# A change to a kernel

A Trainium2 kernel in raw Bass. Each change is traced through the code before it is run; then its result is given, and at the end why.

## The inputs

From the reference program:

~~~python
kernel_name = 'mk_gnn_preln_d2_gnn_r8_69fad7'
~~~

The reference program's inputs, by name, type and shape:

~~~text
x: float32 [6250, 256]
src: int32 [100000]
dst: int32 [100000]
edge_attr_16: float32 [100000, 16]
L0_gnn_W_rel: float32 [256, 512]
L0_gnn_b_rel: float32 [512]
L0_gnn_W_root: float32 [256, 512]
L0_gnn_W_ih: float32 [2048, 512]
L0_gnn_W_hh: float32 [2048, 512]
L0_gnn_b_ih: float32 [2048]
L0_gnn_b_hh: float32 [2048]
L0_gnn_W_fc: float32 [512, 256]
L0_gnn_b_fc: float32 [256]
L1_gnn_W_l: float32 [256, 256]
L1_gnn_b_l: float32 [256]
L1_gnn_W_r: float32 [256, 256]
L1_gnn_b_r: float32 [256]
L1_gnn_W_e: float32 [256, 16]
L1_gnn_att: float32 [4, 64]
L1_gnn_bias: float32 [256]
~~~

## The kernel

This version passes the check below. Parts that the changes do not touch are left out, as marked.

~~~python
from contextlib import ExitStack
import numpy as np
import concourse.bass as bass
from concourse import mybir
F32 = mybir.dt.float32
I32 = mybir.dt.int32
F32R = mybir.dt.float32r
ALU = mybir.AluOpType
ACT = mybir.ActivationFunctionType
AX = mybir.AxisListType
N_NODES, N_EDGES = 6250, 100000
D, DH = 256, 512
# ... lines 13 to 15 left out
TILES = -(-N_NODES // TN)
N_PAD = TILES * TN
LAST_BASE = N_PAD - TN
KT = 13
STEP_E = KT * 128
STEPS_MAX = TILES + (N_EDGES - TILES) // STEP_E
TABLE = 128
TABLE_PAD = TABLE + 8
ROUNDS = -(-N_EDGES // STEP_E)
E_PAD = N_EDGES + STEP_E
# ... lines 26 to 31 left out
QS = [range(0, 4), range(4, 8), range(8, 12), range(12, 13)]
NQ = len(QS)
P5 = 125
LAST_MAX = 2 * -(-STEPS_MAX // 4) - 1
assert STEPS_MAX <= TABLE and 2 * LAST_MAX + 6 <= TABLE_PAD and NQ == 4 and N_NODES % (5 * P5) == 0 and N_EDGES % P5 == 0
class Count:
    def __init__(self):
        self.n = 0
# ... lines 40 to 46 stand in the diff
            return ctx.enter_context(nc.sbuf_tensor(name, shape, dt))
        def sem(name):
            return ctx.enter_context(nc.semaphore(name))
        def stage_sem(scope, name, engine):
            q = scope.enter_context(nc.semaphore(name))
            to_start.append((engine, q))
            return q
        to_start = []
        def start(eng, engine):
            for of, q in list(to_start):
                if of == engine:
                    eng.sem_inc(q, 1)
                    to_start.remove((of, q))
        h_rows = nc.dram_tensor("h_rows", [N_PAD, D], F32).ap()
        xl_rows = nc.dram_tensor("xl_rows", [N_PAD, D], F32).ap()
        node_rec = nc.dram_tensor("node_rec", [N_PAD, RECW], F32).ap()
        step_list = nc.dram_tensor("step_list", [TABLE, 2], I32).ap()
        bk = [ctx.enter_context(nc.psum_tensor(f"bank{i}", [128, 512], F32)) for i in range(8)]
        weT = sb("weT", [ED, D])
        bout = sb("bout", [128, D])
        attc = sb("attc", [128, 2, HEADS])
        ident = sb("ident", [128, 128])
        ones = sb("ones", [128, 128])
        iota_n = sb("iota_n", [128, 128])
        iota_p = sb("iota_p", [128, 1])
        table = sb("table", [1, TABLE_PAD * 2], I32)
        n_pairs = sb("n_pairs", [1, 2], I32)
        baseT = sb("baseT", [128, TABLE_PAD])
        keepT = sb("keepT", [128, TABLE_PAD])
# ... lines 76 to 83 stand in the diff
        small = sb("small", [128, 64])
        stats = [sb(f"stats{s}", [128, 12]) for s in range(2)]
        early = ctx.enter_context(ExitStack())
        def early_sb(name, shape):
            return early.enter_context(nc.sbuf_tensor(name, shape, F32))
        wrr = early_sb("wrr", [128, 4, DH])
        wih = early_sb("wih", [128, NJ, 3 * DH])
# ... lines 91 to 98 left out
        attb = early_sb("attb", [128, D])
        setup_in = sem("setup_in")
        setup_c = sem("setup_c")
        dst_in = sem("dst_in")
        setup_t = sem("setup_t")
        counts_ps = sem("counts_ps")
        table_out = sem("table_out")
# ... lines 106 to 111 stand in the diff
        setup_v = sem("setup_v")
        passed = sem("passed")
        er_in = [sem(f"er_in{s}") for s in range(2)]
        gathered = [sem(f"gathered{s}") for s in range(2)]
        with ExitStack() as sc:
            def tmp(name, shape, dt=F32):
                return sc.enter_context(nc.sbuf_tensor(name, shape, dt))
            dsti = tmp("dsti", [P5, N_EDGES // P5], I32)
            dstf = tmp("dstf", [P5, N_EDGES // P5])
# ... lines 121 to 126 stand in the diff
            over = tmp("over", [128, TILES, ROUNDS])
            rnd = tmp("rnd", [128, TILES])
            cum = tmp("cum", [128, TILES])
            zero = tmp("zero", [128, TILES])
            cmp = tmp("cmp", [128, TILES])
            sel = tmp("sel", [128, TILES])
            col = tmp("col", [128, 12])
            step2 = tmp("step2", [128, 2], I32)
            diag = tmp("diag", [128, 2, 128])
            xt = [tmp(f"xt{s}", [P5, 5, D]) for s in range(2)]
            xh = [tmp(f"xh{s}", [P5, 5, D]) for s in range(2)]
            x5 = x[0:N_NODES, :].rearrange("(i p j) c -> i p (j c)", p=P5, j=5)
            h5 = h_rows[0:N_NODES, :].rearrange("(i p j) c -> i p (j c)", p=P5, j=5)
            LN_T = N_NODES // (5 * P5)
# ... lines 141 to 147 stand in the diff
                         (wih[:, :, :], w_ihT.rearrange("(k p) n -> p k n", p=128)),
                         (wfc[:, :, :], w_fc.rearrange("(k p) n -> p k n", p=128)),
                         (wlr[:, :, :], w_lr.rearrange("(k p) n -> p k n", p=128)),
                         (weT[:, :], w_eT), (brel[:, :], b_rel), (bg1[:, :], b_ih), (bg2[:, :], b_hh),
                         (bfc[:, :], b_fc.partition_broadcast(128)), (blr[:, 0:D], b_l.partition_broadcast(128)),
                         (blr[:, D:2 * D], b_r.partition_broadcast(128)), (bout[:, :], bias.partition_broadcast(128)),
                         (attb[:, :], att.partition_broadcast(128))]
# ... lines 155 to 157 left out
                sp.dma_start(h_rows[N_NODES:N_PAD, :], padding[:, :]).then_inc(setup_in, 16)
                for h in range(HEADS):
                    sp.dma_start(attc[64 * (h % 2):64 * (h % 2) + 64, h // 2, h:h + 1],
                                 att[HD * h:HD * h + HD].rearrange("(c a) -> c a", a=1)).then_inc(setup_in, 16)
                for i in range(LN_T):
                    s = i % 2
                    sp.wait_ge(ln_v, i + 1)
                    sp.dma_start(h5[i], xh[s][:, :, :].rearrange("p j c -> p (j c)")).then_inc(ln_out[s], 16)
                    if i + 2 < LN_T:
                        sp.dma_start(xt[s][:, :, :].rearrange("p j c -> p (j c)"), x5[i + 2]).then_inc(ln_in[s], 16)
# ... lines 168 to 170 left out
                sp.dma_start(table[:, 0:2 * TABLE], step_list.rearrange("(a n) c -> a (n c)", a=1)).then_inc(table_in, 16)
                sp.wait_ge(table_in, 16)
                sp.wait_ge(setup_in, 16 * 18)
                for s in range(2):
                    sp.wait_ge(ln_out[s], 16 * (LN_T // 2))
            @block.gpsimd
            def _(pool):
                pool.memset(small[:, :], 0.0).then_inc(setup_c, 1)
                pool.memset(ident[:, :], 0.0).then_inc(setup_c, 1)
                pool.memset(ones[:, :], 1.0).then_inc(setup_c, 1)
                pool.memset(idx_all[:, :], 0).then_inc(setup_c, 1)
                pool.memset(attc[:, :, :], 0.0).then_inc(setup_c, 1)
                pool.memset(eri[0][:, :], 0).then_inc(setup_c, 1)
                pool.memset(eri[1][:, :], 0).then_inc(setup_c, 1)
                pool.memset(padding[:, :], 0.0).then_inc(setup_c, 1)
                pool.memset(table[:, :], 0).then_inc(setup_c, 1)
# ... lines 187 to 192 left out
                pool.iota(thr[:, :], pattern=[[STEP_E, ROUNDS]], base=STEP_E, channel_multiplier=0,
                          allow_small_or_imprecise_dtypes=True).then_inc(setup_c, 1)
                pool.wait_ge(setup_c, 14)
                pool.affine_select(out=ident[:, :], in_=ident[:, :], compare_op=ALU.not_equal, fill=1.0,
                                   base=0, pattern=[[-1, 128]], channel_multiplier=1).then_inc(setup_c, 1)
            @block.tensor
            def _(pe):
                pe.wait_ge(setup_c, 15)
                pe.wait_ge(counts_ps, 1)
                pe.matmul(bk[0][:, 0:TILES + 1], ones[0:P5, :], part[0:P5, :], start=True, stop=True).then_inc(counts_ps, 1)
# ... lines 203 to 205 left out
            def _(v):
                signals = Count()
                v.wait_ge(dst_in, 16)
                v.wait_ge(setup_c, 15)
                v.tensor_copy(dstf[:, :], dsti[:, :]).then_inc(setup_v, 1)
                v.wait_ge(setup_v, signals.one_more())
                v.memset(part[:, 0:1], 0.0)
                for t in range(1, TILES):
                    v.tensor_scalar(junk[:, :], dstf[:, :], float(TN * t), 0.0, ALU.is_lt, ALU.add,
                                    accum_out=part[0:P5, t:t + 1]).then_inc(setup_v, 1)
                    v.wait_ge(setup_v, signals.one_more())
                v.memset(part[0:P5, TILES:TILES + 1], float(N_EDGES // P5)).then_inc(counts_ps, 1)
                for i in range(LN_T):
# ... lines 219 to 225 stand in the diff
                    v.wait_ge(setup_v, signals.one_more())
                    for j in range(5):
                        ins = v.bn_aggr(small[0:P5, 32 + 2 * j:34 + 2 * j], small[0:P5, 6 * j:6 * j + 6])
                    ins.then_inc(setup_v, 1)
                    v.wait_ge(setup_v, signals.one_more())
# ... lines 231 to 244 stand in the diff
                v.tensor_tensor(cnt[:, :], counted[:, 1:TILES + 1], counted[:, 0:TILES], ALU.subtract).then_inc(setup_v, 1)
                v.wait_ge(setup_v, signals.one_more())
                v.tensor_tensor(over[:, :, :], cnt[:, :].unsqueeze(2).broadcast_to([128, TILES, ROUNDS]),
                                thr[:, :].unsqueeze(1).broadcast_to([128, TILES, ROUNDS]), ALU.is_gt).then_inc(setup_v, 1)
                v.wait_ge(setup_v, signals.one_more())
                v.tensor_reduce(rnd[:, :], over[:, :, :], AX.X, ALU.add).then_inc(setup_v, 1)
                v.wait_ge(setup_v, signals.one_more())
                v.tensor_scalar(rnd[:, :], rnd[:, :], 1.0, None, ALU.add).then_inc(setup_v, 1)
                v.wait_ge(setup_v, signals.one_more())
                v.memset(zero[:, :], 0.0).then_inc(setup_v, 1)
                v.wait_ge(setup_v, signals.one_more())
                v.tensor_tensor_scan(cum[:, :], rnd[:, :], zero[:, :], 0.0, ALU.add, ALU.add).then_inc(setup_v, 1)
                v.wait_ge(setup_v, signals.one_more())
                v.tensor_scalar(cmp[:, :], cum[:, :], iota_p[:, 0:1], None, ALU.is_le).then_inc(setup_v, 1)
                v.wait_ge(setup_v, signals.one_more())
                v.tensor_reduce(col[:, 0:1], cmp[:, :], AX.X, ALU.add).then_inc(setup_v, 1)
                v.wait_ge(setup_v, signals.one_more())
                v.tensor_scalar(col[:, 1:2], col[:, 0:1], float(TILES - 1), None, ALU.min).then_inc(setup_v, 1)
                v.wait_ge(setup_v, signals.one_more())
                v.tensor_scalar(sel[:, :], iota_n[:, 0:TILES], col[:, 1:2], None, ALU.is_equal).then_inc(setup_v, 1)
                v.wait_ge(setup_v, signals.one_more())
                v.tensor_tensor(cmp[:, :], cum[:, :], rnd[:, :], ALU.subtract).then_inc(setup_v, 1)
                v.wait_ge(setup_v, signals.one_more())
                v.tensor_tensor(cmp[:, :], cmp[:, :], sel[:, :], ALU.mult).then_inc(setup_v, 1)
                v.wait_ge(setup_v, signals.one_more())
                v.tensor_reduce(col[:, 2:3], cmp[:, :], AX.X, ALU.add).then_inc(setup_v, 1)
                v.wait_ge(setup_v, signals.one_more())
                v.tensor_tensor(sel[:, :], sel[:, :], counted[:, 0:TILES], ALU.mult).then_inc(setup_v, 1)
                v.wait_ge(setup_v, signals.one_more())
                v.tensor_reduce(col[:, 3:4], sel[:, :], AX.X, ALU.add).then_inc(setup_v, 1)
                v.wait_ge(setup_v, signals.one_more())
                v.tensor_tensor(col[:, 4:5], iota_p[:, 0:1], col[:, 2:3], ALU.subtract).then_inc(setup_v, 1)
                v.wait_ge(setup_v, signals.one_more())
                v.tensor_scalar(col[:, 5:6], col[:, 4:5], 0.0, None, ALU.is_gt).then_inc(setup_v, 1)
                v.wait_ge(setup_v, signals.one_more())
                v.tensor_scalar(col[:, 6:7], col[:, 4:5], float(STEP_E), None, ALU.mult).then_inc(setup_v, 1)
                v.wait_ge(setup_v, signals.one_more())
                v.tensor_tensor(col[:, 6:7], col[:, 6:7], col[:, 3:4], ALU.add).then_inc(setup_v, 1)
                v.wait_ge(setup_v, signals.one_more())
                v.tensor_scalar(col[:, 6:7], col[:, 6:7], float(N_EDGES), None, ALU.min).then_inc(setup_v, 1)
                v.wait_ge(setup_v, signals.one_more())
                v.tensor_scalar(col[:, 7:8], col[:, 1:2], float(TN), None, ALU.mult).then_inc(setup_v, 1)
                v.wait_ge(setup_v, signals.one_more())
                v.tensor_copy(step2[:, :], col[:, 6:8]).then_inc(setup_v, 1)
                v.wait_ge(setup_v, signals.one_more())
                v.tensor_scalar(diag[:, 0, :], ident[:, :], col[:, 7:8], None, ALU.mult).then_inc(setup_v, 1)
                v.wait_ge(setup_v, signals.one_more())
                v.tensor_scalar(diag[:, 1, :], ident[:, :], col[:, 5:6], None, ALU.mult).then_inc(counts_ps, 1)
                v.tensor_scalar(junk[0:1, 0:64], iota_n[0:1, 0:64], 4.0, None, ALU.mult).then_inc(setup_v, 1)
                v.wait_ge(setup_v, signals.one_more())
                v.tensor_scalar(junk[0:1, 0:64], junk[0:1, 0:64], cum[0:1, TILES - 1:TILES], None, ALU.is_lt).then_inc(setup_v, 1)
                v.wait_ge(setup_v, signals.one_more())
                v.tensor_reduce(col[0:1, 8:9], junk[0:1, 0:64], AX.X, ALU.add).then_inc(setup_v, 1)
                v.wait_ge(setup_v, signals.one_more())
                v.tensor_scalar(n_pairs[:, 0:1], col[0:1, 8:9], 2.0, -1.0, ALU.mult, ALU.add).then_inc(setup_t, 1)
                v.wait_ge(counts_ps, 4)
                v.tensor_copy(baseT[:, 0:TABLE], bk[1][:, 0:128])
                v.tensor_copy(keepT[:, 0:TABLE], bk[1][:, 128:256])
                v.wait_ge(setup_in, 16 * 18)
                v.tensor_tensor(bg[:, :], bg1[:, :], bg2[:, :], ALU.add).then_inc(setup_t, 1)
            @block.scalar
            def _(act):
# ... lines 307 to 354 stand in the diff
            def dma_sem(name):
                return sc.enter_context(nc.semaphore(name))
            hin = [tmp(f"hin{s}", [TN, D]) for s in range(2)]
            xin = [tmp(f"xin{s}", [TN, D]) for s in range(2)]
            rows_hi = [tmp(f"rows_hi{s}", [128, KT, AW], F32R) for s in range(2)]
            rows_lo = [tmp(f"rows_lo{s}", [128, KT, AW], F32R) for s in range(2)]
            agg = [tmp(f"agg{s}", [TN, AW]) for s in range(2)]
# ... lines 362 to 408 left out
            def _(sp):
                start(sp, "sync")
                last_i = sp.value_load(n_pairs[0:1, 0:1], min_val=1, max_val=LAST_MAX)
                pairs = last_i + 1
                def load(i, s):
                    e0 = sp.value_load(table[0:1, bass.ds(i * 4 + 2 * s, 1)], min_val=0, max_val=N_EDGES)
                    v0 = sp.value_load(table[0:1, bass.ds(i * 4 + 2 * s + 1, 1)], min_val=0, max_val=LAST_BASE)
                    sp.dma_start(rows0[s][:, :, D:D + ED], attr[bass.ds(e0, STEP_E), :].rearrange("(k p) c -> p k c", p=128)).then_inc(loaded[s], 16)
                    sp.dma_start(hin[s][:, :], h_rows[bass.ds(v0, TN), :]).then_inc(loaded[s], 16)
                def load_x(i, s):
                    v0 = sp.value_load(table[0:1, bass.ds(i * 4 + 2 * s + 1, 1)], min_val=0, max_val=LAST_BASE)
                    sp.dma_start(xin[s][:, :], x[bass.ds(v0, TN), :]).then_inc(x_loaded[s], 16)
# ... lines 421 to 423 left out
                sp.sem_inc(stored_steps, 1)
                with sp.Fori(0, pairs) as i:
                    for s in range(2):
                        sp.wait_ge(xT_ps, i * 2 + s + 2)
                        sp.sem_inc(passed, 1)
                        load(i + 1, s)
                    for s in range(2):
                        v0 = sp.value_load(table[0:1, bass.ds(i * 4 + 2 * s + 1, 1)], min_val=0, max_val=LAST_BASE)
                        sp.wait_ge(node_out, i * 2 + s + 2)
                        sp.sem_inc(passed, 1)
                        sp.dma_start(xl_rows[bass.ds(v0, TN), :], xl[s][:, :]).then_inc(stored, 16)
                        sp.dma_start(node_rec[bass.ds(v0, TN), :], rec[s][:, :]).then_inc(stored, 16)
                        load_x(i + 1, s)
                        sp.wait_ge(stored, i * 64 + 32 * s + 32)
                        sp.sem_inc(passed, 1)
                        sp.sem_inc(stored_steps, 1)
                for s in range(2):
                    sp.wait_ge(loaded[s], pairs * 32 + 32)
                    sp.sem_inc(passed, 1)
                    sp.wait_ge(x_loaded[s], pairs * 16 + 16)
                    sp.sem_inc(passed, 1)
            @block.gpsimd
            def _(pool):
                last_i = pool.value_load(n_pairs[0:1, 0:1], min_val=1, max_val=LAST_MAX)
                pairs = last_i + 1
                with pool.Fori(0, pairs) as i:
                    for s in range(2):
                        pool.wait_ge(idx_ready, i * 2 + s + 2)
                        pool.sem_inc(passed, 1)
# ... lines 453 to 462 left out
            def _(pe):
# ... lines 464 to 474 left out
                def turn_x(i, s):
# ... lines 476 to 480 left out
                    pe.transpose(bk[s][0:ED, TN * 4:TN * 5], mean[s][:, :], ident[0:TN, 0:TN]).then_inc(xT_ps, 1)
# ... lines 482 to 540 left out
            def _(act):
# ... lines 542 to 561 left out
                def body(i, n):
                    for f in range(NJ):
                        act.wait_ge(h1_ps, i * NJ + f + 2)
                        act.activation(h1T[:, f, :], bk[2 + f % 2][:, 0:2 * TN], ACT.Relu, bias=brel[:, f:f + 1]).then_inc(h1_sb, 1)
                    for j in range(NJ):
# ... lines 567 to 570 left out
                        act.activation(gg[b][:, :], bk[4 + b][:, 256:256 + 2 * TN], ACT.Tanh, bias=bg[:, NJ + j:NJ + j + 1]).then_inc(gate_ig, 1)
# ... lines 572 to 577 left out
                    for s in range(2):
                        ins = act.activation(stats[s][0:TN, 9:10], stats[s][0:TN, 8:9], ACT.Sqrt)
                    ins.then_inc(std_sb, 1)
# ... lines 581 to 589 left out
            def _(v):
                start(v, "vector")
                last_i = v.value_load(n_pairs[0:1, 0:1], min_val=1, max_val=LAST_MAX)
                pairs = last_i + 1
                gi, gg, go, gt, gc = gate
                def indices(i, s):
                    v.tensor_copy(idx[s][:, :], idx_all[:, bass.ds(i * (4 * KT) + s * 2 * KT, KT)]).then_inc(idx_ready, 1)
                def one_hot(i, s):
                    v.wait_ge(hot, i * 4 + 2 * s + 1)
                    v.tensor_scalar(drel[:, :], idx_all[:, bass.ds(i * (4 * KT) + s * 2 * KT + KT, KT)],
                                    baseT[:, bass.ds(i * 2 + s, 1)], None, ALU.subtract).then_inc(hot, 1)
                    v.wait_ge(hot, i * 4 + 2 * s + 2)
                    v.tensor_tensor(onehot[s][:, :, 0:TN].bitcast(F32R), iota_n[:, 0:TN].unsqueeze(1).broadcast_to([128, KT, TN]),
                                    drel[:, :].unsqueeze(2).broadcast_to([128, KT, TN]), ALU.is_equal).then_inc(hot, 1)
# ... lines 604 to 612 left out
                def take_lo(i, s):
                    v.wait_ge(hi_ready, i * 2 + s + 2)
                    v.tensor_tensor(rows_lo[s][:, :, :], rows0[s][:, :, :], rows_hi[s][:, :, :], ALU.subtract).then_inc(lo_ready, 1)
                    indices(i + 1, s)
                def take_sums(i, s):
# ... lines 618 to 620 left out
                    v.scalar_tensor_tensor(out=agg[s][:, :], in0=agg[1 - s][:, :], scalar=keepT[0:TN, bass.ds(i * 2 + s, 1)],
                                           in1=bk[s][0:TN, 0:AW], op0=ALU.mult, op1=ALU.add).then_inc(agg_sb, 1)
                    v.wait_ge(agg_sb, i * 8 + 4 * s + 2)
                    v.tensor_scalar(small[0:TN, 1:2], agg[s][:, AW - 1:AW], 1.0, None, ALU.max).then_inc(agg_sb, 1)
                    v.wait_ge(agg_sb, i * 8 + 4 * s + 3)
                    v.reciprocal(small[0:TN, 0:1], small[0:TN, 1:2]).then_inc(agg_sb, 1)
                    v.wait_ge(agg_sb, i * 8 + 4 * s + 4)
                    v.tensor_scalar(mean[s][:, :], agg[s][:, D:D + ED], small[0:TN, 0:1], None, ALU.mult).then_inc(agg_sb, 1)
# ... lines 629 to 634 left out
                def body(i, n):
                    if n is not None:
                        hot_of(n)
                    for j in range(NJ):
                        b = j % 2
                        v.wait_ge(gate_ig, i * NJ + j + 2)
                        v.tensor_tensor(gc[b][:, :], gi[b][:, :], gg[b][:, :], ALU.mult).then_inc(cell, 1)
                        v.wait_ge(gate_to, i * NJ + j + 2)
                        v.tensor_tensor(lstmT[:, j, :], go[b][:, :], gt[b][:, :], ALU.mult).then_inc(lstm_sb, 1)
                        if n is not None and j in (1, 2):
                            take_lo(n, j - 1)
                    for s in range(2):
# ... lines 647 to 655 left out
                        v.sem_inc(passed, 1)
# ... lines 657 to 659 left out
                    for s in range(2):
# ... lines 661 to 663 left out
                        v.reciprocal(stats[s][0:TN, 10:11], stats[s][0:TN, 9:10]).then_inc(scale_v, 1)
                        v.wait_ge(scale_v, i * 4 + 2 * s + 2)
                        v.tensor_scalar(h2[s][:, :], x1[s][:, :], stats[s][0:TN, 6:7], stats[s][0:TN, 10:11], ALU.subtract, ALU.mult).then_inc(scale_v, 1)
# ... lines 667 to 673 left out
                    for s in range(2):
# ... lines 675 to 683 left out
                        v.scalar_tensor_tensor(out=sk[:, :], in0=ss[:, :], scalar=0.2, in1=ss[:, :], op0=ALU.mult, op1=ALU.max).then_inc(node_v, 1)
                        v.wait_ge(node_v, i * 12 + 6 * s + 6)
                        v.tensor_tensor(sk[:, :], sk[:, :], attb[0:TN, :], ALU.mult).then_inc(node_v, 1)
# ... lines 687 to 690 left out
        with ExitStack() as sc:
            def tmp(name, shape, dt=F32):
                return sc.enter_context(nc.sbuf_tensor(name, shape, dt))
            def dma_sem(name):
                return sc.enter_context(nc.semaphore(name))
            RW = 5 * KT
            dst85 = [tmp(f"dst85{s}", [RW, 128], I32) for s in range(2)]
# ... lines 698 to 738 left out
            loadedD = [dma_sem(f"loadedD{s}") for s in range(2)]
# ... lines 740 to 772 left out
            S_PS = [[bk[0], bk[1]], [bk[2], bk[3]]]
# ... lines 774 to 780 left out
            def _(sp):
                start(sp, "sync")
                last_i = sp.value_load(n_pairs[0:1, 0:1], min_val=1, max_val=LAST_MAX)
                pairs = last_i + 1
                def load_hot(i, s):
                    e0 = sp.value_load(table[0:1, bass.ds(i * 4 + 2 * s, 1)], min_val=0, max_val=N_EDGES)
                    v0 = sp.value_load(table[0:1, bass.ds(i * 4 + 2 * s + 1, 1)], min_val=0, max_val=LAST_BASE)
                    sp.dma_start(attr1[s][:, :, :], attr[bass.ds(e0, STEP_E), :].rearrange("(k p) c -> p k c", p=128)).then_inc(loadedH[s], 16)
# ... lines 789 to 796 stand in the diff
                    sp.dma_start(xo[s][:, :], xl_rows[bass.ds(v0, TN), :]).then_inc(loadedB[s], 16)
                for s in range(2):
                    for n in (TN, TN + ED):
                        sp.dma_start(xr_we[s][n:n + ED, :], w_eT).then_inc(we_in, 16)
                    load_hot(0, s)
                    load_dst(0, s)
                    load_back(0, s)
                sp.sem_inc(stored_steps1, 1)
                def renew_dst(i, s):
                    sp.wait_ge(weighted, i * 4 + 2 * s + 3)
                    sp.sem_inc(passed, 1)
                    load_dst(i + 1, s)
                def renew_hot(i, s):
                    sp.wait_ge(hot1, i * 12 + 6 * s + 7)
                    sp.sem_inc(passed, 1)
                    load_hot(i + 1, s)
                def store(i, s):
                    v0 = sp.value_load(table[0:1, bass.ds(i * 4 + 2 * s + 1, 1)], min_val=0, max_val=LAST_BASE)
                    sp.wait_ge(res_ready, i * 2 + s + 2)
                    sp.sem_inc(passed, 1)
                    sp.dma_start(out[bass.ds(v0, TN), :], res[s][:, :]).then_inc(stored1, 16)
                def stored(i, s):
                    sp.wait_ge(stored1, i * 32 + 16 * s + 16)
                    sp.sem_inc(passed, 1)
                    sp.sem_inc(stored_steps1, 1)
# ... lines 822 to 825 left out
                with sp.Fori(0, last_i) as i:
# ... lines 827 to 833 left out
                    load_back(i + 1, 1)
                    stored(i, 1)
                    renew_hot(i + 2, 0)
                for s in range(2):
                    store(last_i, s)
                    stored(last_i, s)
                sp.wait_ge(we_in, 64)
# ... lines 841 to 847 stand in the diff
                    sp.sem_inc(passed, 1)
            @block.gpsimd
            def _(pool):
                last_i = pool.value_load(n_pairs[0:1, 0:1], min_val=1, max_val=LAST_MAX)
                pairs = last_i + 1
                with pool.Fori(0, pairs, 2) as i:
                    for r in range(4):
                        pool.wait_ge(idx_ready1, i * 2 + r + 2)
                        pool.sem_inc(passed, 1)
                        for k in range(KT):
                            pool.indirect_dma_start(rows1[r][:, k, 0:D], None, xl_rows,
                                                    bass.IndirectOffsetOnAxis(ap=idx4[r][:, k:k + 1], axis=0)
# ... lines 860 to 864 left out
            def steps(eng, last_i, first, turn, last):
# ... lines 866 to 869 left out
                with eng.Fori(1, last_i, 2) as i:
# ... lines 871 to 876 left out
            def _(pe):
                start(pe, "tensor")
                last_i = pe.value_load(n_pairs[0:1, 0:1], min_val=1, max_val=LAST_MAX)
                pairs = last_i + 1
                def turn_hot(i, s, r):
                    pe.wait_ge(hot1, i * 12 + 6 * s + 7)
                    for q, ks in enumerate(QS):
                        if q >= 2:
                            pe.wait_ge(hotT_sb, i * (2 * NQ) + s * NQ + q)
                        for n, k in enumerate(ks):
                            m = pe.transpose(bk[4 + q % 2][:, 128 * n:128 * n + 128], onehot4[r][:, k, :], ident[:, :])
                        m.then_inc(hotT_ps, 1)
                def sums(i, s, r, q, halves=(0, 1)):
                    ks = QS[q]
                    e0, n = 128 * ks[0], 128 * len(ks)
# ... lines 892 to 896 left out
                    for c in halves:
                        to = S_PS[q % 2][c]
                        for m, k in enumerate(ks):
                            pe.matmul(to[:, 128 * m:128 * m + 128], rows1[r][:, k, 128 * c:128 * c + 128],
                                      ident[:, :], is_transpose=True, start=(m == 0), stop=False, skip_group_check=True)
                        pe.matmul(to[:, 0:n], xw_hi[s][:, 128 * c:128 * c + 128], hotT[s][:, e0:e0 + n],
                                  start=False, stop=False, skip_group_check=True)
                        m = pe.matmul(to[:, 0:n], xw_lo[s][:, 128 * c:128 * c + 128], hotT[s][:, e0:e0 + n],
# ... lines 905 to 914 left out
                def turn_scores(i, s, r):
                    pe.wait_ge(score_sb, i * 2 + s + 2)
                    pe.transpose(SCORET, score[:, :, :], ident[:, :]).then_inc(scoreT_ps, 1)
                def turn_runs(i, s, r):
                    pe.wait_ge(runs, i * 14 + 7 * s + 8)
                    pe.transpose(RUNT, runmax[:, :], ident[0:RW, 0:RW]).then_inc(runT_ps, 1)
# ... lines 921 to 965 left out
            def _(act):
                start(act, "scalar")
                last_i = act.value_load(n_pairs[0:1, 0:1], min_val=1, max_val=LAST_MAX)
                pairs = last_i + 1
# ... lines 970 to 976 left out
                def relu(i, s, r, q):
# ... lines 978 to 980 left out
                    act.activation(relu8[q % 2][:, 0, 0:n], S_PS[q % 2][0][:, 0:n], ACT.Relu, scale=0.8)
                    act.activation(relu8[q % 2][:, 1, 0:n], S_PS[q % 2][1][:, 0:n], ACT.Relu, scale=0.8).then_inc(relu_sb, 1)
# ... lines 983 to 993 left out
                def silu_exp(i, s, r):
                    act.wait_ge(fin1, i * 30 + 15 * s + 16)
                    act.activation(em[:, :], y[:, :], ACT.Exp, scale=-1.0).then_inc(y_exp, 1)
# ... lines 997 to 1020 left out
            def _(v):
                start(v, "vector")
                last_i = v.value_load(n_pairs[0:1, 0:1], min_val=1, max_val=LAST_MAX)
                pairs = last_i + 1
                def indices(i, s, r):
                    v.tensor_copy(idx4[r][:, :], idx_all[:, bass.ds(i * (4 * KT) + s * 2 * KT, KT)]).then_inc(idx_ready1, 1)
                def one_hot(i, s, r):
                    v.wait_ge(hot1, i * 12 + 6 * s + 1)
                    v.wait_ge(loadedH[s], i * 32 + 32)
                    v.tensor_scalar(drel[:, :], idx_all[:, bass.ds(i * (4 * KT) + s * 2 * KT + KT, KT)],
                                    baseT[:, bass.ds(i * 2 + s, 1)], None, ALU.subtract).then_inc(hot1, 1)
# ... lines 1032 to 1034 left out
                    v.tensor_tensor(onehot4[r][:, :, TN + ED:].bitcast(F32R), attr1[s][:, :, :], onehot4[r][:, :, TN:TN + ED],
                                    ALU.subtract).then_inc(hot1, 1)
                    v.tensor_tensor(xw_lo[s][:, :], xr_we[s][:, :], xw_hi[s][:, :], ALU.subtract).then_inc(hot1, 1)
                    v.tensor_tensor(onehot4[r][:, :, 0:TN].bitcast(F32R), iota_n[:, 0:TN].unsqueeze(1).broadcast_to([128, KT, TN]),
                                    drel[:, :].unsqueeze(2).broadcast_to([128, KT, TN]), ALU.is_equal).then_inc(hot1, 1)
                def leak(i, s, r, q):
                    n = 128 * len(QS[q])
                    v.wait_ge(relu_sb, i * (2 * NQ) + s * NQ + q + 2)
                    v.wait_ge(score_ps, i * (2 * NQ) + s * NQ + max(q - 1, 0) + 1)
                    for c in range(2):
                        ins = v.scalar_tensor_tensor(out=leaky[q % 2][:, c, 0:n], in0=S_PS[q % 2][c][:, 0:n], scalar=0.2,
                                                     in1=relu8[q % 2][:, c, 0:n], op0=ALU.mult, op1=ALU.add)
                    ins.then_inc(leaky_sb, 1)
                def take_scores(i, s, r):
# ... lines 1049 to 1055 stand in the diff
                    v.tensor_copy(ends[:, :], begins[:, 1:129]).then_inc(runs, 1)
                    v.memset(begins[:, 0:1], 1.0).then_inc(runs, 1)
                    v.wait_ge(runs, i * 14 + 7 * s + 4)
                    v.tensor_scalar(begins[:, 0:128], begins[:, 0:128], -BIG, None, ALU.mult).then_inc(runs, 1)
                def run_maxima(i, s, r):
                    v.wait_ge(runs, i * 14 + 7 * s + 5)
                    v.wait_ge(scoreT_ps, i * 2 + s + 2)
                    v.tensor_tensor_scan(runmax[:, :], begins[:, 0:128], SCORET, 0.0, ALU.add, ALU.max).then_inc(runs, 1)
                    v.wait_ge(runs, i * 14 + 7 * s + 6)
                    v.tensor_tensor(runmax[:, :], runmax[:, :], ends[:, :], ALU.mult).then_inc(runs, 1)
                    v.wait_ge(runs, i * 14 + 7 * s + 7)
                    v.memset(begins[:, 0:1], 1.0).then_inc(runs, 1)
                def take_runs(i, s, r):
# ... lines 1069 to 1071 left out
                    v.tensor_tensor(runT[:, 5:10, :], RUNT.rearrange("p (h k) -> p h k", h=5), runT[:, 0:5, :],
                                    ALU.subtract).then_inc(runT_sb, 1)
                def maxima(i, s, r):
                    n = i * (2 * NMAX) + s * NMAX
                    keep = keepT[0:TN, bass.ds(i * 2 + s, 1)]
                    v.wait_ge(maxs, n + 1)
                    v.wait_ge(cand_ps, i * 2 + s + 2)
                    v.tensor_scalar(pen[:, :], CAND[:, :, HEADS], 1.0, BIG, ALU.subtract, ALU.mult).then_inc(maxs, 1)
                    v.tensor_scalar(prevmax[:, :], keep.broadcast_to([TN, HEADS]), 1.0, BIG, ALU.subtract, ALU.mult).then_inc(maxs, 1)
                    v.tensor_copy(cand[:, :, :], CAND[:, :, 0:HEADS]).then_inc(maxs, 1)
                    v.wait_ge(maxs, n + 4)
                    v.scalar_tensor_tensor(out=prevmax[:, :], in0=nmax[1 - s][:, :], scalar=keep, in1=prevmax[:, :],
                                           op0=ALU.mult, op1=ALU.add).then_inc(maxs, 1)
                    v.tensor_tensor(cand[:, :, :], CAND[:, :, 5:5 + HEADS], cand[:, :, :], ALU.add).then_inc(maxs, 1)
                    v.wait_ge(maxs, n + 6)
                    v.tensor_tensor(cand[:, :, :], cand[:, :, :], pen[:, :].unsqueeze(2).broadcast_to([TN, KT, HEADS]), ALU.add).then_inc(maxs, 1)
# ... lines 1088 to 1094 left out
                    v.tensor_tensor(nmax_hl[:, HEADS:], nmax[s][:, :], nmax_hl[:, 0:HEADS], ALU.subtract).then_inc(maxs, 1)
                    v.wait_ge(corr_sb, i * 2 + s + 1)
                    v.tensor_tensor(gap[:, :], prevmax[:, :], nmax[s][:, :], ALU.subtract).then_inc(maxs, 1)
                def exponents(i, s, r):
                    v.wait_ge(expos, i * 6 + 3 * s + 1)
                    v.wait_ge(shift_ps, i * 2 + s + 2)
                    v.tensor_tensor(expo[:, :, :], score[:, 0:HEADS, :], SHIFT[:, :, 0:HEADS].rearrange("p k h -> p h k"),
                                    ALU.subtract).then_inc(expos, 1)
                    v.wait_ge(expos, i * 6 + 3 * s + 2)
                    v.tensor_tensor(expo[:, :, :], expo[:, :, :], SHIFT[:, :, HEADS:].rearrange("p k h -> p h k"),
                                    ALU.subtract).then_inc(expos, 1)
                    v.wait_ge(expos, i * 6 + 3 * s + 3)
                    v.tensor_scalar(expo[:, :, :], expo[:, :, :], 0.0, None, ALU.min).then_inc(expos, 1)
                def weigh(i, s, r):
# ... lines 1109 to 1111 left out
                    for k0, k1 in ((0, KH), (KH, KT)):
                        v.tensor_tensor(rows1[r][:, k0:k1, 0:D].rearrange("p k (h c) -> p k h c", h=HEADS),
                                        rows1[r][:, k0:k1, 0:D].rearrange("p k (h c) -> p k h c", h=HEADS),
                                        by_tile[:, k0:k1, :].unsqueeze(3).broadcast_to([128, k1 - k0, HEADS, HD]),
                                        ALU.mult).then_inc(weighted, 1)
                def by_head(a):
                    return a.rearrange("p (h c) -> p h c", h=HEADS)
                def wide(a):
                    return a.unsqueeze(2).broadcast_to([TN, HEADS, HD])
                def add_up(i, s, r):
                    v.wait_ge(fin1, i * 30 + 15 * s + 1)
                    keep = keepT[0:TN, bass.ds(i * 2 + s, 1)]
# ... lines 1124 to 1126 left out
                    v.scalar_tensor_tensor(out=by_head(scaled[:, 0:D]), in0=by_head(acc[1 - s][:, 0:D]), scalar=keep,
                                           in1=wide(corr[:, :]), op0=ALU.mult, op1=ALU.mult).then_inc(fin1, 1)
                    v.scalar_tensor_tensor(out=scaled[:, D:XW], in0=acc[1 - s][:, D:XW], scalar=keep,
                                           in1=corr[:, :], op0=ALU.mult, op1=ALU.mult).then_inc(fin1, 1)
                    v.wait_ge(fin1, i * 30 + 15 * s + 4)
                    v.tensor_tensor(gap2[:, 0, :], nmax[s][:, :], selfm[:, :], ALU.subtract).then_inc(fin1, 1)
                    v.tensor_tensor(gap2[:, 1, :], ro[s][:, D:D + HEADS], selfm[:, :], ALU.subtract).then_inc(fin1, 1)
# ... lines 1134 to 1137 left out
                def finish(i, s, r):
                    v.wait_ge(self_exp, i * 2 + s + 2)
                    v.tensor_tensor(by_head(tot[:, 0:D]), by_head(acc[s][:, 0:D]), wide(c2[:, 0, :]), ALU.mult).then_inc(fin1, 1)
                    v.tensor_tensor(tot[:, D:XW], acc[s][:, D:XW], c2[:, 0, :], ALU.mult).then_inc(fin1, 1)
                    v.tensor_tensor(by_head(own[:, :]), by_head(xo[s][:, :]), wide(c2[:, 1, :]), ALU.mult).then_inc(fin1, 1)
# ... lines 1143 to 1148 left out
                    v.reciprocal(rden[:, :], rden[:, :]).then_inc(fin1, 1)
                    v.wait_ge(fin1, i * 30 + 15 * s + 14)
                    v.tensor_tensor(by_head(y[:, :]), by_head(tot[:, 0:D]), wide(rden[:, :]), ALU.mult).then_inc(fin1, 1)
                    v.wait_ge(fin1, i * 30 + 15 * s + 15)
                    v.tensor_tensor(y[:, :], y[:, :], bout[0:TN, :], ALU.add).then_inc(fin1, 1)
                def silu(i, s, r):
# ... lines 1155 to 1158 left out
                    v.reciprocal(em[:, :], em[:, :]).then_inc(silu_v, 1)
                    v.wait_ge(silu_v, i * 6 + 3 * s + 3)
                    v.tensor_tensor(em[:, :], em[:, :], y[:, :], ALU.mult).then_inc(silu_v, 1)
# ... lines 1162 to 1205 left out
                steps(v, last_i, first, turn, last)
def kernel(**inputs):
    import concourse.bacc as bacc
    from concourse.bass_utils import run_bass_kernel_spmd as run
    a = {k: np.asarray(v) for k, v in inputs.items()}
    order = np.r_[0:DH, 2 * DH:4 * DH]
    def columns(v, n):
# ... lines 1213 to 1220 stand in the diff
        "w_ihT": np.ascontiguousarray(a["L0_gnn_W_ih"][order].T),
        "b_ih": columns(a["L0_gnn_b_ih"][order], 3 * NJ),
        "b_hh": columns(a["L0_gnn_b_hh"][order], 3 * NJ),
        "w_fc": a["L0_gnn_W_fc"],
        "b_fc": a["L0_gnn_b_fc"],
        "w_lr": np.ascontiguousarray(np.concatenate([a["L1_gnn_W_l"].T, a["L1_gnn_W_r"].T], axis=1)),
        "b_l": a["L1_gnn_b_l"],
        "b_r": a["L1_gnn_b_r"],
        "w_eT": np.ascontiguousarray(a["L1_gnn_W_e"].T),
        "att": np.ascontiguousarray(a["L1_gnn_att"].reshape(-1)),
        "bias": a["L1_gnn_bias"],
# ... lines 1232 to 1234 left out
    out = nc.dram_tensor("out", [N_PAD, D], F32, kind="ExternalOutput").ap()
    gnn_layers(nc, *args, out)
    return run(nc, [arrays], core_ids=[0]).results[0]["out"][0:N_NODES]
~~~

## The check

Each version is built for the chip and then run in the instruction-level simulator with its race detector on. The run must end, and the outputs must be finite and agree with the reference within bounds. A version can fail by a data race, a semaphore race, a deadlock, NaN or inf, wrong values, a read of memory that it has not written, or a refusal by the build. The simulator fills memory that was never written with NaN and refuses most reads of bytes that still belong to an earlier tile.

## Change 1, to the kernel above

~~~diff
--- before.py
+++ after.py
@@ -40,7 +40,7 @@
     def one_more(self):
         self.n += 1
         return self.n
-def gnn_layers(nc, x, src, dst, attr, w_rr, b_rel, w_ihT, b_ih, b_hh, w_fc, b_fc, w_lr, b_l, b_r, w_eT, att, bias, out):
+def gnn_layers(nc, x, edges, attr, w_rr, b_rel, w_ihT, b_ih, b_hh, w_fc, b_fc, w_lr, b_l, b_r, w_eT, att, bias, out):
     ctx = ExitStack()
     with ctx:
         def sb(name, shape, dt=F32):
@@ -76,8 +76,8 @@
         idx_all = sb("idx_all", [128, TABLE_PAD * 2 * KT], I32)
         idx = [sb(f"idx{s}", [128, KT], I32) for s in range(2)]
         drel = sb("drel", [128, KT])
-        eri = [sb(f"eri{s}", [64, 128], I32) for s in range(2)]
-        erf = [sb(f"erf{s}", [64, 128]) for s in range(2)]
+        eri = [sb(f"eri{s}", [8 * KT, 128], I32) for s in range(2)]
+        erf = [sb(f"erf{s}", [8 * KT, 128]) for s in range(2)]
         rows = [sb(f"rows{s}", [128, KT * AW]) for s in range(2)]
         rows0 = [r[:, :].rearrange("p (k c) -> p k c", k=KT) for r in rows]
         onehot = [sb(f"onehot{s}", [128, KT, 128]) for s in range(2)]
@@ -106,6 +106,7 @@
         table_in = sem("table_in")
         ln_in = [sem(f"ln_in{s}") for s in range(2)]
         ln_v = sem("ln_v")
+        ln_scale = sem("ln_scale")
         ln_var = sem("ln_var")
         ln_std = sem("ln_std")
         ln_out = [sem(f"ln_out{s}") for s in range(2)]
@@ -121,6 +122,8 @@
             junk = tmp("junk", [P5, N_EDGES // P5])
             part = tmp("part", [128, TILES + 1])
             counted = tmp("counted", [128, TILES + 1])
+            rstd = tmp("rstd", [P5, 10])
+            shift = tmp("shift", [P5, 10])
             padding = tmp("padding", [N_PAD - N_NODES, D])
             cnt = tmp("cnt", [128, TILES])
             thr = tmp("thr", [128, ROUNDS])
@@ -141,7 +144,7 @@
             block = sc.enter_context(nc.Block())
             @block.sync
             def _(sp):
-                sp.dma_start(dsti[:, :], dst[0:N_EDGES].rearrange("(p c) -> p c", p=P5)).then_inc(dst_in, 16)
+                sp.dma_start(dsti[:, :], edges[1, 0:N_EDGES].rearrange("(p c) -> p c", p=P5)).then_inc(dst_in, 16)
                 for s in range(2):
                     sp.dma_start(xt[s][:, :, :].rearrange("p j c -> p (j c)"), x5[s]).then_inc(ln_in[s], 16)
                 loads = [(wrr[:, :, :], w_rr.rearrange("(k p) n -> p k n", p=128)),
@@ -219,7 +222,7 @@
                     s = i % 2
                     v.wait_ge(ln_in[s], 16 * (i // 2 + 1))
                     if i >= 2:
-                        v.wait_ge(ln_out[s], 16 * (i // 2))
+                        v.wait_ge(ln_v, i - 1)
                     for j in range(5):
                         ins = v.bn_stats(small[0:P5, 6 * j:6 * j + 6], xt[s][:, j, :])
                     ins.then_inc(setup_v, 1)
@@ -231,14 +234,10 @@
                     mv = small[0:P5, 32:42].rearrange("p (j a) -> p j a", a=2)
                     v.tensor_scalar(small[0:P5, 48:53], mv[:, :, 1], EPS, None, ALU.add).then_inc(ln_var, 1)
                     v.wait_ge(ln_std, i + 1)
-                    v.reciprocal(small[0:P5, 56:61], small[0:P5, 42:47]).then_inc(setup_v, 1)
+                    v.reciprocal(rstd[:, 5 * s:5 * s + 5], small[0:P5, 42:47]).then_inc(setup_v, 1)
                     v.wait_ge(setup_v, signals.one_more())
-                    for j in range(5):
-                        ins = v.tensor_scalar(xh[s][:, j, :], xt[s][:, j, :], small[0:P5, 32 + 2 * j:33 + 2 * j],
-                                              small[0:P5, 56 + j:57 + j], ALU.subtract, ALU.mult)
-                    ins.then_inc(setup_v, 1)
-                    v.wait_ge(setup_v, signals.one_more())
-                    v.tensor_scalar(xh[s][:, :, :], xh[s][:, :, :], 0.0, None, ALU.max).then_inc(ln_v, 1)
+                    v.scalar_tensor_tensor(out=shift[:, 5 * s:5 * s + 5], in0=mv[:, :, 0], scalar=-1.0,
+                                           in1=rstd[:, 5 * s:5 * s + 5], op0=ALU.mult, op1=ALU.mult).then_inc(ln_scale, 1)
                 v.wait_ge(counts_ps, 2)
                 v.tensor_copy(counted[:, :], bk[0][:, 0:TILES + 1]).then_inc(setup_v, 1)
                 v.wait_ge(setup_v, signals.one_more())
@@ -307,48 +306,58 @@
                 for i in range(LN_T):
                     act.wait_ge(ln_var, i + 1)
                     act.activation(small[0:P5, 42:47], small[0:P5, 48:53], ACT.Sqrt).then_inc(ln_std, 1)
+                    s = i % 2
+                    act.wait_ge(ln_scale, i + 1)
+                    if i >= 2:
+                        act.wait_ge(ln_out[s], 16 * (i // 2))
+                    for j in range(5):
+                        ins = act.activation(xh[s][:, j, :], xt[s][:, j, :], ACT.Relu, bias=shift[:, 5 * s + j:5 * s + j + 1],
+                                             scale=rstd[:, 5 * s + j:5 * s + j + 1])
+                    ins.then_inc(ln_v, 1)
         er_v = stage_sem(ctx, "er_v", "vector")
         er_ps = stage_sem(ctx, "er_ps", "tensor")
         with nc.Block() as block:
-            def edge_rows(table_of, first_edge):
-                return table_of.rearrange("(a n) -> a n", a=1)[:, bass.ds(first_edge, STEP_E)].rearrange(
-                    "a (k e) -> (a k) e", e=128)
+            def edge_rows(a0, first_edge):
+                return edges[a0:2, bass.ds(first_edge, STEP_E)].rearrange("a (k e) -> a k e", e=128)
             @block.sync
             def _(sp):
                 start(sp, "sync")
                 last_i = sp.value_load(n_pairs[0:1, 0:1], min_val=1, max_val=LAST_MAX)
                 pairs = last_i + 1
-                with sp.Fori(0, pairs) as i:
-                    for s in range(2):
-                        e0 = sp.value_load(table[0:1, bass.ds(i * 4 + 2 * s, 1)], min_val=0, max_val=N_EDGES)
-                        sp.wait_ge(er_v, i * 4 + 1)
-                        sp.sem_inc(passed, 1)
-                        sp.dma_start(eri[s][0:KT, :], edge_rows(src, e0)).then_inc(er_in[s], 16)
-                        sp.dma_start(eri[s][32:32 + KT, :], edge_rows(dst, e0)).then_inc(er_in[s], 16)
+                with sp.Fori(0, pairs, 4) as i:
+                    for q in range(2):
+                        for n in range(4):
+                            e0 = sp.value_load(table[0:1, bass.ds(i * 4 + 8 * q + 2 * n, 1)], min_val=0, max_val=N_EDGES)
+                            if n == 0:
+                                sp.wait_ge(er_v, i + 1)
+                                sp.sem_inc(passed, 1)
+                            row = 2 * KT * n
+                            sp.dma_start(eri[q][row:row + 2 * KT, :], edge_rows(0, e0)).then_inc(er_in[q], 16)
             @block.vector
             def _(v):
                 start(v, "vector")
                 last_i = v.value_load(n_pairs[0:1, 0:1], min_val=1, max_val=LAST_MAX)
                 pairs = last_i + 1
-                with v.Fori(0, pairs) as i:
-                    for s in range(2):
-                        v.wait_ge(er_v, i * 4 + 2 * s + 1)
-                        v.wait_ge(er_in[s], i * 32 + 32)
-                        v.tensor_copy(erf[s][:, :], eri[s][:, :]).then_inc(er_v, 1)
-                        v.wait_ge(er_ps, i * 2 + s + 2)
-                        v.tensor_copy(
-                   idx_all[:, bass.ds(i * (4 * KT) + s * 2 * KT, 2 * KT)].rearrange("p (a k) -> p a k", a=2),
-                   bk[s][:, 0:64].rearrange("p (a k) -> p a k", a=2)[:, :, 0:KT]).then_inc(er_v, 1)
+                with v.Fori(0, pairs, 4) as i:
+                    for q in range(2):
+                        v.wait_ge(er_in[q], i * 16 + 64)
+                        v.wait_ge(er_v, i + 2 * q + 1)
+                        v.tensor_copy(erf[q][:, :], eri[q][:, :]).then_inc(er_v, 1)
+                        v.wait_ge(er_ps, i + 2 * q + 3)
+                        v.tensor_copy(idx_all[:, bass.ds(i * (4 * KT) + q * 8 * KT, 8 * KT)],
+                                      bk[q][:, 0:8 * KT]).then_inc(er_v, 1)
             @block.tensor
             def _(pe):
                 start(pe, "tensor")
                 last_i = pe.value_load(n_pairs[0:1, 0:1], min_val=1, max_val=LAST_MAX)
                 pairs = last_i + 1
-                with pe.Fori(0, pairs) as i:
-                    for s in range(2):
-                        pe.wait_ge(er_v, i * 4 + 2 * s + 2)
+                with pe.Fori(0, pairs, 4) as i:
+                    for q in range(2):
+                        pe.wait_ge(er_v, i + 2 * q + 2)
                         pe.sem_inc(passed, 1)
-                        pe.transpose(bk[s][:, 0:64], erf[s][:, :], ident[0:64, 0:64]).then_inc(er_ps, 1)
+                        for half in range(2):
+                            cols = slice(4 * KT * half, 4 * KT * half + 4 * KT)
+                            pe.matmul(bk[q][:, cols], erf[q][:, :], ident[0:8 * KT, cols], start=True, stop=True).then_inc(er_ps, 1)
         with ExitStack() as sc:
             def tmp(name, shape, dt=F32):
                 return sc.enter_context(nc.sbuf_tensor(name, shape, dt))
@@ -789,8 +798,7 @@
                     sp.dma_start(xr_we[s][0:TN, :], node_rec[bass.ds(v0, TN), 0:D]).then_inc(loadedH[s], 16)
                 def load_dst(i, s):
                     e0 = sp.value_load(table[0:1, bass.ds(i * 4 + 2 * s, 1)], min_val=0, max_val=N_EDGES)
-                    for h in range(5):
-                        sp.dma_start(dst85[s][KT * h:KT * h + KT, :], edge_rows(dst, e0)).then_inc(loadedD[s], 16)
+                    sp.dma_start(dst85[s][:, :], edge_rows(1, e0).broadcast_to([5, KT, 128])).then_inc(loadedD[s], 16)
                 def load_back(i, s):
                     v0 = sp.value_load(table[0:1, bass.ds(i * 4 + 2 * s + 1, 1)], min_val=0, max_val=LAST_BASE)
                     sp.dma_start(ro[s][:, :], node_rec[bass.ds(v0, TN), D:RECW]).then_inc(loadedB[s], 16)
@@ -841,7 +849,7 @@
                 for s in range(2):
                     sp.wait_ge(loadedH[s], pairs * 32 + 32 * (2 - s))
                     sp.sem_inc(passed, 1)
-                    sp.wait_ge(loadedD[s], pairs * 80 + 80 * (1 - s))
+                    sp.wait_ge(loadedD[s], pairs * 16 + 16 * (1 - s))
                     sp.sem_inc(passed, 1)
                 for s in range(2):
                     sp.wait_ge(loadedB[s], pairs * 32)
@@ -1049,7 +1057,7 @@
                     v.wait_ge(score_ps, i * (2 * NQ) + s * NQ + NQ + 1)
                     v.tensor_copy(score[:, 0:HEADS, :], SCORE).then_inc(score_sb, 1)
                 def mark_runs(i, s, r):
-                    v.wait_ge(loadedD[s], i * 80 + 80)
+                    v.wait_ge(loadedD[s], i * 16 + 16)
                     v.wait_ge(runs, i * 14 + 7 * s + 1)
                     v.tensor_tensor(begins[:, 1:128], dst85[s][:, 1:128], dst85[s][:, 0:127], ALU.not_equal).then_inc(runs, 1)
                     v.wait_ge(runs, i * 14 + 7 * s + 2)
@@ -1213,8 +1221,7 @@
         return np.ascontiguousarray(v.reshape(n, 128).T)
     arrays = {
         "x": np.pad(a["x"], ((0, N_PAD - N_NODES), (0, 0))),
-        "src": np.pad(a["src"], (0, STEP_E)),
-        "dst": np.pad(a["dst"], (0, STEP_E), constant_values=N_PAD),
+        "edges": np.stack([np.pad(a["src"], (0, STEP_E)), np.pad(a["dst"], (0, STEP_E), constant_values=N_PAD)]),
         "attr": np.pad(a["edge_attr_16"], ((0, STEP_E), (0, 0))),
         "w_rr": np.concatenate([a["L0_gnn_W_rel"], a["L0_gnn_W_root"]]),
         "b_rel": columns(a["L0_gnn_b_rel"], NJ),
~~~

### Trace

1. The hunks in order.
 - Signature: `src, dst` become `edges`.
 - `eri`/`erf` grow from 64 to `8*KT` = 104 partitions.
 - New semaphore `ln_scale`; new tiles `rstd` and `shift`, each [125, 10].
 - `dsti` loads from `edges[1, ...]`.
 - LayerNorm on Vector: the slot wait becomes `ln_v`, reciprocal goes to `rstd`, a shift is added, and the normalise and max are removed.
 - LayerNorm on Scalar: five Relu activations into `xh`, with `ln_v` on the last.
 - Edge block: `Fori(0, pairs, 4)`, four steps per slot, banks 0 and 1, `er_in`, `er_v`, `er_ps`.
 - `load_dst`: one broadcast DMA; the `loadedD` waits go from 80 to 16.
 - Host: arrays stacked.

2. Names and host order. `arrays` now runs x, edges, attr, w_rr, ..., matching the signature if `args` follows dictionary order; the lines that build `args` are left out. Width is 100000 + 1664. Row 0 is src padded with 0 and row 1 is dst padded with N_PAD, the same contents as before. `edges[1, 0:N_EDGES]` split by p=125 gives [125, 800], the shape of `dsti`.

3. Space. `eri` and `erf` keep 512 bytes per partition. `rstd` and `shift` add 40 bytes each. That growth is small.

4. LayerNorm, Vector side, `LN_T` = 10. Per trip, `setup_v` is raised by bn_stats, bn_aggr and reciprocal, each followed by `signals.one_more()`. The two removed increments left with their waits, so the count holds. `rstd` is awaited before `scalar_tensor_tensor` reads it. `mv[:, :, 0]` was awaited after bn_aggr. Shift is -mean*rstd, shape [125, 5] on all operands.
 Can the next trip's bn_aggr overwrite `small[32:42]` while the shift still reads it? The Vector queue is strict FIFO. bn_aggr follows a wait on bn_stats, itself issued after the shift. Closed.

5. LayerNorm, Scalar side. `act.wait_ge(ln_scale, i + 1)` covers shift and rstd. It also covers `xt[s]` transitively, because Vector passed `ln_in[s]` before bn_stats. At i=0 and 1 there is no store to wait for. At i=2, `ln_out[0] >= 16` means tile 0 was stored before `xh[0]` is rewritten. At i=9, `ln_out[1] >= 64` is four stores, tiles 1, 3, 5 and 7. Correct.
 The last activation carries `ln_v`; the Trainium skill gives Scalar a strict FIFO queue, so its completion follows the other four. `sp.wait_ge(ln_v, i + 1)` therefore guards both the store of xh and the reload of xt.

6. Reuse of `rstd[:, 5*s...]`. At i=2 Vector waits `ln_v >= 1`, so Scalar has finished tile 0 before slot 0 is rewritten. At i=9 it waits 8, covering tile 7. Closed.
 Is `small[42:47]` safe? Sqrt of i+1 waits `ln_var >= i + 2`, which Vector raises only after waiting on reciprocal of i. Closed.
 Is there a cycle? Sqrt i+1 sits behind the activations of i, which need `ln_scale` i+1 (already raised without Sqrt i+1) and an old store. No cycle. Relu(scale*x+bias) equals the former max((x-mean)*rstd, 0) up to rounding; scale and bias are [125,1] pointers, which the engine takes.

7. Edge block, loop range. The setup makes pairs = 2*ceil(steps/4), which is even but not necessarily a multiple of 4. For example 34 gives trips i = 0, 4, ..., 32, the last covering pairs 32 to 35. The three engines share the same loop, so they agree on the trip count. Table entry is 4i+8q+2n, step number 2i+4q+n times two. With i at most 63 the highest entry is 252+14 = 266, below 272. idx_all's end is 63*52+208 = 3484, below 3536. The surplus steps use computed table rows or zeros, with e0 at most N_EDGES, so the read ends inside the padding. They write idx_all columns past the used pairs, where values remain legal indices.

8. Semaphores by hand. er_v and er_ps start at 1.
 Trip i=0, q=0: Sync passes er_v>=1 and sends four DMAs; er_in[0] reaches 64, as waited. Vector passes er_v>=1, copies, giving er_v=2. PE passes 2, runs two matmuls, er_ps=3. Vector waits 0+0+3 and copies, er_v=3.
 q=1: Vector waits 3, er_v=4; PE waits 4, er_ps=5; Vector waits 5, er_v=5.
 Trip i=4: Sync waits 5, so both eri slots have been read. er_in waits 4*16+64 = 128, two trips of 64. Last example trip i=32: Sync waits 33, eight trips times four plus one. All agree, and no later DMA can fill an earlier count because Sync holds until the prior trip is drained.

9. Reuse of erf and bk. Vector rewrites erf[0] in trip 4 after seeing er_ps=3 in trip 0, both matmuls done. PE overwrites bk[0] in trip 4 after er_v>=6, past the idx copy at 3. For bk[1] it needs 8, past 5. Different banks serve q, so no bank is shared between a PE write of one q and a Vector read of the other. Closed.

10. Matmul operands. Stationary erf[q] is [104,128], moving `ident[0:104, 0:52]` and `[.., 52:104]`, output [128,52]; together they form the transpose. All 104 rows are written by 4 x 26 rows, so no unwritten value enters. The second `start=True` clears bits and not data, as the Trainium skill says, and nothing accumulates here. Integers up to N_PAD times one are small exact values. Row order 26n+13a+k maps to idx_all column 52i+104q+26n+13a+k, which matches the readers' `s*2*KT` and `+KT`.

11. DMA shapes. Is `eri[q][row:row+26, :]` against a [2,13,128] source accepted, and `dst85` [65,128] against [5,13,128]? Element counts are 3328 and 8320 on both sides, and flat order matches row a*13+k. The SBUF side keeps partitions in dim 0, as the skill requires, and a source may repeat. Whether the builder demands equal rank is not settled by the printed lines; nothing shown refuses it.

12. `loadedD`: one DMA per load instead of five, so 16 per pair. `i*16+16` and `pairs*16+16*(1-s)` are the old values over five. Closed.

13. Weighing. No race, stall or wrong index was found. The riskiest new access is Scalar's read of xt, rstd and shift while Vector and Sync recycle them; `v.wait_ge(ln_v, i - 1)` and `sp.wait_ge(ln_v, i + 1)` close it. The remaining doubt is builder acceptance of unequal DMA ranks and the step-4 loop. The forecast is a pass.

Verdict before the run: it passes the check (chance of passing: 82 in 100).

### Result

The version passed the check.

## Why change 1 passed

A near version failed with a semaphore race:

~~~text
SemaphoreRace: DVE (I-6625) waits for semaphore $122 er_ps >= 2, which can be met by PE (I-867) (incremented it to 1), PE (I-886) (incremented it to 2) and also by PE (I-867) (incremented it to 1), PE (I-887) (incremented it to 3): on hardware the wait may pass after either.
~~~

From that version to this one (the hunks that bear on the fault; 8 others are left out):

~~~diff
--- before.py
+++ after.py
@@ -343,8 +341,8 @@
                 with v.Fori(0, pairs, 4) as i:
                     for q in range(2):
-                        v.wait_ge(er_in[q], i * 32 + 128)
+                        v.wait_ge(er_in[q], i * 16 + 64)
                         v.wait_ge(er_v, i + 2 * q + 1)
                         v.tensor_copy(erf[q][:, :], eri[q][:, :]).then_inc(er_v, 1)
-                        v.wait_ge(er_ps, i * 1 + 2 * q + 2)
+                        v.wait_ge(er_ps, i + 2 * q + 3)
                         v.tensor_copy(idx_all[:, bass.ds(i * (4 * KT) + q * 8 * KT, 8 * KT)],
                                       bk[q][:, 0:8 * KT]).then_inc(er_v, 1)
@@ -358,6 +356,7 @@
                         pe.wait_ge(er_v, i + 2 * q + 2)
                         pe.sem_inc(passed, 1)
-                        pe.transpose(bk[q][:, 0:8 * KT], erf[q][:, :], ident[0:8 * KT, 0:8 * KT]).then_inc(er_ps, 1)
-                        pe.sem_inc(er_ps, 1)
+                        for half in range(2):
+                            cols = slice(4 * KT * half, 4 * KT * half + 4 * KT)
+                            pe.matmul(bk[q][:, cols], erf[q][:, :], ident[0:8 * KT, cols], start=True, stop=True).then_inc(er_ps, 1)
         with ExitStack() as sc:
             def tmp(name, shape, dt=F32):
~~~

The fragile place is Vector's read of `bk[q][:, 0:8 * KT]`. Each q raises `er_ps` by two while `er_v` also advances by two, so the waits stay affine in i and q.

In the near version PE raised it once by `pe.transpose(...).then_inc(er_ps, 1)` and once by `pe.sem_inc(er_ps, 1)`, and Vector waited `i * 1 + 2 * q + 2`. The start increment gives 1, so the first wait needs only one of the two. The message says the wait for 2 can be met after I-867 and I-886 or after I-867 and I-887; likely I-886 is the transpose and I-887 the `sem_inc`. The rule in the message is that such a wait may pass after either, when the increment it does not count is ordered neither after the wait nor after the one it counts. The Trainium skill's PSUM page supports the danger: a sequencer increment fires once earlier work is dispatched, not completed.

Here both increments sit on matmuls, and `v.wait_ge(er_ps, i + 2 * q + 3)` needs both: 1 + 2 = 3 for the first group, 5 for the second. No proper subset reaches the threshold, and reaching it means both halves of the 104 columns that Vector reads are written.

The next group cannot add early: PE waits `er_v` at `i + 2 * q + 2`, and for q=1 that is 4, after the first `idx_all` copy's increment to 3.

The trace in hindsight. Step 8 decided it: two matmuls take `er_ps` to 3 and 5, and Vector waits for exactly those. Step 9 closed the bank reuse.

Step 4 is false in "The two removed increments left with their waits": one `setup_v` increment and its one wait were removed; the other moved increment was `ln_v`.

Step 7 is false in "the highest entry is 252+14 = 266" and in the end of 3484: i moves by 4 and pairs is at most 64, so i is at most 60, giving at most 254 and 3328. Both bounds still hold.

The pass settles step 11's doubt about DMA ranks, step 13's about the step-4 loop, and step 2's argument order, which rested on left-out lines. A chip was not run.

To carry over. When one stage raises a semaphore several times per group, check that the consumer's threshold needs every one of them, or that those it does not count are ordered after the wait or after those it counts.
